# A change to a kernel

A Trainium2 kernel in raw Bass. Each change is traced through the code before it is run; then its result is given, and at the end why.

## The inputs

From the reference program:

~~~python
kernel_name = 'mk_conv_preact_d2_conv_nhwc128_r4_1607e8'
~~~

The reference program's inputs, by name, type and shape:

~~~text
x: float32 [1, 96, 96, 32]
L0_conv_mask: float32 [1, 96, 96]
L0_conv_ln_gamma: float32 [32]
L0_conv_ln_beta: float32 [32]
L0_conv_w_bias: float32 [4, 32]
L0_conv_wq: float32 [4, 32, 32]
L0_conv_wk: float32 [4, 32, 32]
L0_conv_wv: float32 [4, 32, 32]
L0_conv_wg: float32 [4, 32, 32]
L0_conv_bg: float32 [4, 32]
L0_conv_wo: float32 [32, 128]
L0_conv_bo: float32 [32]
L1_conv_mask: float32 [1, 96, 96]
L1_conv_ln_in_w: float32 [32]
L1_conv_ln_in_b: float32 [32]
L1_conv_a_g_w: float32 [32, 32]
L1_conv_a_g_b: float32 [32]
L1_conv_a_p_w: float32 [32, 32]
L1_conv_a_p_b: float32 [32]
L1_conv_b_g_w: float32 [32, 32]
L1_conv_b_g_b: float32 [32]
L1_conv_b_p_w: float32 [32, 32]
L1_conv_b_p_b: float32 [32]
L1_conv_g_w: float32 [32, 32]
L1_conv_g_b: float32 [32]
L1_conv_ln_out_w: float32 [32]
L1_conv_ln_out_b: float32 [32]
L1_conv_z_w: float32 [32, 32]
L1_conv_z_b: float32 [32]
~~~

## The kernel

This version passes the check below. Parts that the changes do not touch are left out, as marked.

~~~python
from contextlib import ExitStack
import concourse.bass as bass
from concourse import mybir
N = 96
C = 32
H = 4
HD = H * C
COPIES = 4
P = 128
TOKENS = N * N
GROUP = 4
BLOCKS = N // GROUP
GN = GROUP * N
CHUNKS = 4
CB = BLOCKS // CHUNKS
BODY = 8
SLOTS = 4
GATES = 3
VALUES = 2
PW = (GATES + VALUES) * C
BANK = 512
QUADS = BLOCKS // 4
FIRST_STACK = 4
STORES = 3
EPS = 1e-5
INF = 1e9
def triangle_kernel(nc, x, mask0, gamma0, beta0, w_bias, wq, wk, wv, wg, bg, wo, bo,
                    mask1, ln_in_w, ln_in_b, a_g_w, a_g_b, a_p_w, a_p_b, b_g_w, b_g_b, b_p_w, b_p_b,
                    g_w, g_b, ln_out_w, ln_out_b, z_w, z_b, out):
    f32 = mybir.dt.float32
    f32r = mybir.dt.float32r
    ALU = mybir.AluOpType
    ACT = mybir.ActivationFunctionType
    AX = mybir.AxisListType
    ctx = ExitStack()
    with ctx:
        def sb(name, shape, dt=f32):
            return ctx.enter_context(nc.sbuf_tensor(name, shape, dt))
        def sem(name):
            return ctx.enter_context(nc.semaphore(name))
        maps = sb("maps", [N, 3, BLOCKS, GROUP, C])
        xt = maps[:, 0]
        res = sb("res", [N, BLOCKS, GROUP, C])
        work = maps[:, 1]
        square = maps[:, 2]
        gate_sb = sb("gate_sb", [N, BLOCKS, GROUP, C])
        x_stack = sb("x_stack", [P, GROUP, BLOCKS, N], f32r)
        ident = sb("ident", [P, P])
# ... lines 49 to 69 left out
        gb = sb("gb", [P, 6])
# ... lines 71 to 82 left out
        members = sb("members", [P, GROUP])
# ... lines 84 to 88 left out
        tri_z = sb("tri_z", [P, GROUP, C])
        tri_b = sb("tri_b", [P, PW + C], f32r)
        rows_hi = sb("rows_hi", [2, PW + C], f32r)
        lo_row = sb("lo_row", [2, 1])
        ones_r = sb("ones_r", [P, N], f32r)
        stat = sb("stat", [P, QUADS + 6])
        tok = sb("tok", [N, 4, BLOCKS, GROUP])
# ... lines 96 to 106 left out
        v_sb = sb("v_sb", [P, 2, GROUP, HD])
        g_sb = sb("g_sb", [HD, 2, GROUP, N])
        o_sb = sb("o_sb", [HD, 2, GROUP, N])
        w_wide2 = g_sb.rearrange("p s f n -> p (s f n)")[:, 0:3 * C * GROUP].rearrange(
            "p (n c f) -> p n c f", n=3, f=GROUP)
        SHARED = max(3 * BLOCKS * N, 2 * C * N + BLOCKS * N)
# ... lines 113 to 117 left out
        x_parts = shared[:, BLOCKS * N:3 * BLOCKS * N].rearrange("p (t b j) -> p t b j", t=2, j=N)
        ab = shared[0:N, 0:2 * C * N].rearrange("k (t h i) -> k t h i", t=2, h=C)
        zn_t = shared[:, 2 * C * N:2 * C * N + BLOCKS * N].rearrange("p (b j) -> p b j", j=N)
        tn_t = zn_t
        blocks_t = square.rearrange("j b f c -> j (b f c)").rearrange("j (b c f) -> j b c f", c=C, f=GROUP)
        squared_d = work.rearrange("j b f c -> j (b f c)").rearrange("j (b c f) -> j b c f", c=C, f=GROUP)
        tri_t = xt
        mask_flat = maps[0:2 * GROUP].rearrange("p t b f c -> p (t b f c)").rearrange(
            "p (b n) -> p b n", b=BLOCKS)
        gates_ab, masked = (probs[:, 2 * t:2 * t + 2].rearrange("j s h k -> j s (h k)")[:, :, 0:GROUP * VALUES * C]
                            .rearrange("j s (f c) -> j s f c", f=GROUP) for t in range(2))
        bias_t = gate_sb[0:GROUP * H].rearrange("p b f c -> p (b f c)")[:, 0:BLOCKS * N].rearrange(
            "p (b j) -> p b j", j=N)
        banks = [ctx.enter_context(nc.psum_tensor(f"bank{n}", [P, BANK], f32)) for n in range(8)]
        bank_ug = banks[0]
        bank_v = banks[1]
        bank_w = banks[7]
# ... lines 135 to 145 left out
        dve_chain = sem("dve_chain")
# ... lines 147 to 165 left out
        var_ready = sem("var_ready")
        root_ready = sem("root_ready")
        centering_ready = sem("centering_ready")
        d_done = sem("d_done")
        d_squared = sem("d_squared")
        normed = sem("normed")
        centered = sem("centered")
        squared = sem("squared")
        tri_normed = sem("tri_normed")
        transposed = sem("transposed")
        x_t_ready = sem("x_t_ready")
        parts_ready = sem("parts_ready")
        stacked = sem("stacked")
        stacked_more = sem("stacked_more")
        bias_mm = sem("bias_mm")
# ... lines 181 to 203 left out
        block_t = sem("block_t")
        zn_ready = sem("zn_ready")
        proj_done = sem("proj_done")
        gates_ready = sem("gates_ready")
        ab_ready = sem("ab_ready")
        tri_done = sem("tri_done")
        tri_copied = sem("tri_copied")
        tn_ready = sem("tn_ready")
        z_done = sem("z_done")
        out_ready = sem("out_ready")
        stored = sem("stored")
        def row(v):
            return v.rearrange("(o c) -> o c", o=1)
        def need(eng, s, value):
            if not isinstance(value, int) or value > 0:
                eng.wait_ge(s, value)
# ... lines 220 to 222 left out
        S_AHEAD, T_BEHIND, PV_BEHIND = 2, 3, 4
        U_AHEAD = 3
        Y_AFTER = 2 * GROUP + 1
        STEPS = N - GROUP + Y_AFTER + 2
        def live(r, m):
            return 0 <= BODY * r + m < N if isinstance(r, int) else True
        def group(r, m):
            return r * (BODY // GROUP) + m // GROUP
        def par(m):
            return (m // GROUP) % 2
        def uses(r, m):
            return r + m // BODY + 1
        def run_steps(eng, step):
            for m in range(BODY):
                step(0, m)
            with eng.Fori(1, N // BODY - 2) as r:
                for m in range(BODY):
                    step(r, m)
            for s in range(N - 2 * BODY, STEPS):
                step(s // BODY, s % BODY)
        BIAS_AFTER = 3
        RAW_EARLY = 4
        def raw_bank(q, layer):
            return (q + 4 * layer) % 8
        PROJECT_AFTER = 3
        W_ALL = 3 * HD + H + 6 + C
        CONSTS = 4
        STAGED = 6
        ZEROED = 4
        WEIGHT_DMAS = 16 * (9 + len(norm_rows))
        WEIGHT2_DMAS = 16 * (3 + len(tri_weights) + len(tri_biases))
        block = ctx.enter_context(nc.Block())
        @block.sync
        def _(sp):
            for f in range(GROUP):
                sp.dma_start(xt[:, :, f, :],
                             x[0, f * BLOCKS:(f + 1) * BLOCKS].rearrange("b j c -> j b c")).then_inc(x_loaded[f], 16)
            for n, v in enumerate(norm_rows):
# ... lines 261 to 266 left out
            for n, v in enumerate(tri_biases):
                sp.dma_start(rows_in[:, n * C:(n + 1) * C], row(v).to_broadcast([2, C])).then_inc(weights2_loaded, 16)
            def stack(at, blocks, done):
                for k in range(COPIES):
                    sp.dma_start(x_stack[k * C:(k + 1) * C, :, bass.ds(at, blocks), :].bitcast(f32).rearrange("c f b j -> c f (b j)"),
                                 x_parts[:, k % 2, bass.ds(at, blocks), :].rearrange("p b j -> p (b j)")).then_inc(done, 16)
# ... lines 273 to 284 left out
            def stage(g, p):
                sp.dma_start(xs[:, p].bitcast(f32),
                             x_stack[:, :, bass.ds(g, 1), :].rearrange("p f b j -> p f (b j)").bitcast(f32)
                             ).then_inc(staged[p], 16)
                sp.dma_start(bias_lo[N:N + 2, p].bitcast(f32).rearrange("t f h k -> t f (h k)"),
                             mask_flat[:, bass.ds(g, 1), :]).then_inc(staged[p], 16)
                for t, split_done in enumerate((u_hi, u_lo)):
                    sp.wait_ge(split_done, g + 1)
                    for k in (2 * t, 2 * t + 1):
                        sp.dma_start(
                            u_st[k * C:(k + 1) * C, p].bitcast(f32).rearrange("c h f k -> c h (f k)"),
                            u_split[:, p, t].bitcast(f32)).then_inc(staged[p], 16)
            def step_sp(r, m):
                if m % GROUP or not live(r, m + GROUP):
                    return
                g = group(r, m) + 1
                need(sp, scores_done, GROUP * (g - 1))
                stage(g, par(m + GROUP))
                if m == 0 and live(r, BODY + GROUP * (FIRST_STACK - 2)):
                    need(sp, stacked_more, 16 * COPIES * r)
                    stack(2 * r + FIRST_STACK, 2, stacked_more)
# ... lines 306 to 318 left out
        def _(pool):
            pool.memset(ident[:, :], 0.0).then_inc(ident_zeroed, 1)
            pool.wait_ge(ident_zeroed, 1)
            pool.affine_select(out=ident[:, :], in_=ident[:, :], compare_op=ALU.not_equal, fill=1.0,
                               base=0, pattern=[[-1, P]], channel_multiplier=1).then_inc(ident_made, 1)
            pool.wait_ge(ident_made, 1)
            zeros = (probs_t[N:P, :, :, :], v_sb[N:P, :, :, :], bias_hi[N:P, :, :].bitcast(f32),
                     bias_lo[N:P, :, :, :, :].bitcast(f32))
            for n, at in enumerate(zeros):
                pool.memset(at, 0.0).then_inc(zeroed, 1)
                pool.wait_ge(zeroed, n + 1)
            pool.wait_ge(weights_loaded, WEIGHT_DMAS)
            over_heads = mask_v[:, None, :].to_broadcast([N, H, N])
            pool.tensor_scalar(mask_v[:, :], mask_in[:, :], -1.0, INF, ALU.add, ALU.mult).then_inc(mask_split, 1)
            pool.wait_ge(mask_split, 1)
            pool.tensor_copy(mask_parts[:, 0].bitcast(f32r), over_heads).then_inc(mask_split, 1)
            pool.wait_ge(mask_split, 2)
            pool.tensor_tensor(mask_parts[:, 1].bitcast(f32r), over_heads, mask_parts[:, 0],
                               ALU.subtract).then_inc(mask_split, 1)
            for f in range(GROUP):
                pool.wait_ge(x_loaded[f], 16)
            for n in range(CHUNKS):
                rows = slice(n * CB, (n + 1) * CB)
                pool.tensor_tensor(res[:, rows], xt[:, rows], bo_row[:, None, None, :].to_broadcast([N, CB, GROUP, C]),
                                   ALU.add).then_inc(biased, 1)
            def normalise(r, m):
                if not live(r, m):
                    return
                pool.wait_ge(rden_ready, BODY * r + m + 1)
                pool.tensor_tensor(probs[:, m % SLOTS], probs[:, m % SLOTS],
                                   rden[:, m, :].unsqueeze(2).to_broadcast([N, H, N]),
                                   ALU.mult).then_inc(probs_ready, 1)
            run_steps(pool, normalise)
        @block.scalar
        def _(act):
            act.dma_start(mask_in[:, :], mask0[0]).then_inc(weights_loaded, 16)
            act.dma_start(wq_in[:, :, :], wq.rearrange("h d c -> d h c")).then_inc(weights_loaded, 16)
            act.dma_start(wk_in[:, :, :], wk.rearrange("h d c -> d h c")).then_inc(weights_loaded, 16)
            act.dma_start(wv_in[:, :], wv.rearrange("h d c -> (h d) c")).then_inc(weights_loaded, 16)
            act.dma_start(wg_in[:, :], wg.rearrange("h d c -> (h d) c")).then_inc(weights_loaded, 16)
            act.dma_start(wb_in[:, :], w_bias).then_inc(weights_loaded, 16)
            act.dma_start(wo_in[:, :], wo).then_inc(weights_loaded, 16)
            act.dma_start(bg_col[:, :], bg.rearrange("h (d o) -> (h d) o", o=1)).then_inc(weights_loaded, 16)
            act.dma_start(bo_row[:, :], row(bo).to_broadcast([N, C])).then_inc(weights_loaded, 16)
            def raw_copy(q, layer):
                act.wait_ge(raw_transposed, QUADS * layer + q + 1)
                act.activation(raw_t[:, 4 * q:4 * q + 4].rearrange("p b j -> p (b j)"),
                               banks[raw_bank(q, layer)][:, 0:GN], ACT.Copy,
                               accum_out=stat[:, q:q + 1]).then_inc(raw_copied, 1)
            def load_table(n, function):
                act.activation(table[:, n:n + 1], ident[0:1, 0:1], function)
            def norm_front(layer):
                for q in range(layer and RAW_EARLY, QUADS):
                    raw_copy(q, layer)
                if not layer:
                    first_weights()
                act.wait_ge(mean_ready, layer + 1)
                act.activation(squares_t, raw_t, ACT.Square, bias=stat[:, QUADS + 1:QUADS + 2],
                               accum_out=stat[:, QUADS + 2:QUADS + 3]).then_inc(chan_squared, 1)
                if not layer:
                    first_copies()
                act.wait_ge(var_ready, 2 * layer + 1)
                act.activation(stat[:, QUADS + 4:QUADS + 5], stat[:, QUADS + 3:QUADS + 4],
                               ACT.Sqrt).then_inc(root_ready, 1)
                for q in range(QUADS):
                    act.wait_ge(d_done, QUADS * layer + q + 1)
                    act.activation(squared_d[:, 4 * q:4 * q + 4].rearrange("j b c f -> j (b c f)"),
                                   banks[q][0:N, :], ACT.Square).then_inc(d_squared, 1)
                    if not layer and q < GROUP:
                        second_diagonals(q)
                act.wait_ge(var_ready, 2 * layer + 2)
                act.activation(tok[:, 2], tok[:, 1], ACT.Sqrt).then_inc(root_ready, 1)
            def first_weights():
                act.wait_ge(weights_loaded, WEIGHT_DMAS)
                act.activation(wq_in[:, :, :], wq_in[:, :, :], ACT.Copy, scale=float(C) ** -0.5).then_inc(wq_scaled, 1)
                act.activation(w_wide[0:H], wb_in[:, :].unsqueeze(2).to_broadcast([H, C, GROUP]), ACT.Copy)
                act.activation(norm_wide[:, :, :], norm_in[:, :].unsqueeze(2).to_broadcast([6, C, GROUP]),
                               ACT.Copy).then_inc(widened, 1)
            def first_copies():
                act.wait_ge(prep_mm, 1)
                act.activation(w_all[:, :], bank_w[:, 0:W_ALL], ACT.Copy).then_inc(prep_copied, 1)
                act.wait_ge(weights2_loaded, WEIGHT2_DMAS)
                for n, w in enumerate((tri_in[:, :], tri_in2[:, :], wz_in[:, :])):
                    rows = w.shape[0]
                    act.activation(w_wide2[0:rows, n], w.unsqueeze(2).to_broadcast([rows, C, GROUP]),
                                   ACT.Copy).then_inc(widened, 1)
            def second_diagonals(f):
                of = members[:, f:f + 1]
                act.wait_ge(prep2_mm, 1)
                act.activation(tri_g[:, f, :], bank_w[:, 0:GATES * C], ACT.Copy, scale=of)
                act.activation(tri_v[:, f, :], bank_w[:, GATES * C:PW], ACT.Copy, scale=of)
                act.activation(tri_z[:, f, :], bank_w[:, PW:PW + C], ACT.Copy, scale=of)
                if f == GROUP - 1:
                    act.activation(mask1_t[:, :], bank_w[0:N, PW + C:PW + C + N], ACT.Copy).then_inc(prep2_copied, 1)
# ... lines 413 to 432 left out
            def high_part(g, p):
                act.wait_ge(u_done, g + 1)
                act.activation(u_split[:, p, 0], bank_ug[:, 0:GN], ACT.Copy).then_inc(u_hi, 1)
# ... lines 436 to 452 left out
            def gate_of(g, p):
                act.wait_ge(g_done, g + 1)
                act.activation(g_sb[:, p].rearrange("p i q -> p (i q)"), bank_ug[:, 0:GN], ACT.Tanh,
                               scale=0.5, bias=bg_half[:, 0:1]).then_inc(g_ready, 1)
# ... lines 457 to 469 left out
            def zn_copy(q):
                act.wait_ge(transposed, QUADS + q + 1)
                act.activation(zn_t[:, 4 * q:4 * q + 4, :].rearrange("p b j -> p (b j)"), banks[6 + q % 2][:, 0:GN],
                               ACT.Identity, scale=gb[:, 2:3], bias=gb[:, 3:4]).then_inc(zn_ready, 1)
            for q in range(PROJECT_AFTER + 1):
                zn_copy(q)
            for b in range(BLOCKS):
                if b and b % 4 == 0 and b // 4 + PROJECT_AFTER < QUADS:
                    zn_copy(b // 4 + PROJECT_AFTER)
                act.wait_ge(proj_done, 2 * b + 1)
                need(act, ab_ready, b - 1)
                gates = banks[b % 2][0:N, 0:GATES * HD].rearrange("p (f c) -> p f c", f=GROUP)
                act.activation(gates_ab[:, b % 2], gates[:, :, 0:2 * C], ACT.Sigmoid).then_inc(gates_ready, 1)
                act.activation(gate_sb[:, b], gates[:, :, 2 * C:3 * C], ACT.Sigmoid).then_inc(gates_ready, 1)
            for b in range(C // GROUP):
                act.wait_ge(tri_done, b + 1)
                act.activation(tri_t[:, :, :, b * GROUP:(b + 1) * GROUP].rearrange("p b f h -> p h f b"),
                               banks[4 + b % 4][0:N, 0:GN].rearrange("p (h f b) -> p h f b", h=GROUP, f=GROUP),
                               ACT.Copy).then_inc(tri_copied, 1)
            for n in range(CHUNKS):
                act.wait_ge(centered, n + 1)
                act.activation(square[:, n * CB:(n + 1) * CB], work[:, n * CB:(n + 1) * CB],
                               ACT.Square).then_inc(squared, 1)
            act.wait_ge(var_ready, 5)
            act.activation(tok[:, 2], tok[:, 1], ACT.Sqrt).then_inc(root_ready, 1)
        @block.vector
        def _(dve):
            chain = [0]
            def link(ins):
                chain[0] += 1
                ins.then_inc(dve_chain, 1)
                dve.wait_ge(dve_chain, chain[0])
            def split(dst, hi, src, lows):
                return dve.scalar_tensor_tensor(dst, hi.bitcast(f32), lows, src, ALU.mult, ALU.add)
            for k in range(COPIES):
# ... lines 505 to 522 left out
            def norm_front(src, layer):
                def by_channel(n):
                    return stat[:, QUADS + n:QUADS + n + 1]
                dve.wait_ge(raw_copied, QUADS * (layer + 1))
                dve.tensor_reduce(by_channel(0), stat[:, 0:QUADS], AX.X, ALU.add).then_inc(chan_total, 1)
                dve.wait_ge(chan_mm, 2 * layer + 1)
                dve.tensor_scalar(by_channel(1), bank_stat[:, 0:1], -1.0, None, ALU.mult).then_inc(mean_ready, 1)
                dve.wait_ge(mean_ready, layer + 1)
                dve.tensor_scalar(centered_t, raw_t, by_channel(1), None, ALU.add).then_inc(chan_centered, 1)
                dve.wait_ge(chan_mm, 2 * layer + 2)
                dve.tensor_scalar(by_channel(3), bank_stat[:, 1:2], EPS, None, ALU.add).then_inc(var_ready, 1)
                dve.wait_ge(root_ready, 2 * layer + 1)
                link(dve.reciprocal(by_channel(5), by_channel(4)))
                dve.tensor_scalar(centering_r[:, :, :], centering[:, :, :], by_channel(5), None,
                                  ALU.mult).then_inc(centering_ready, 1)
                if not layer:
                    weight_stacks()
                for q in range(QUADS):
                    at = slice(4 * q, 4 * q + 4)
                    dve.wait_ge(d_squared, QUADS * layer + q + 1)
                    ins = dve.tensor_reduce(tok[:, 0, at], squared_d[:, at].rearrange("j b c f -> j b f c"),
                                            AX.X, ALU.add)
                link(ins)
                inverse_root(2 * layer + 1)
                for q in range(QUADS):
                    at = slice(4 * q, 4 * q + 4)
                    dve.tensor_tensor(blocks_t[:, at], banks[q][0:N, :].rearrange("j (b c f) -> j b c f", c=C, f=GROUP),
                                      tok[:, 3, at].unsqueeze(2).to_broadcast([N, 4, C, GROUP]),
                                      ALU.mult).then_inc(normed, 1)
            def inverse_root(before):
                dve.tensor_scalar(tok[:, 1], tok[:, 0], 1.0 / C, EPS, ALU.mult, ALU.add).then_inc(var_ready, 1)
                dve.wait_ge(root_ready, before + 1)
                link(dve.reciprocal(tok[:, 3], tok[:, 2]))
            def weight_stacks():
                dve.wait_ge(prep_copied, 1)
                link(dve.tensor_copy(w_hi[:, :], w_all[:, 0:3 * HD]))
                for n, dst in enumerate((wa_st, wv_st, wg_st)):
                    to = dst[:, :] if n else dst[:, :].rearrange("p (c h) -> p h c", h=H)
                    hi, w = (t[:, n * HD:(n + 1) * HD] for t in (w_hi, w_all))
                    if not n:
                        hi, w = (v.rearrange("p (h c) -> p h c", h=H) for v in (hi, w))
                    split(to, hi, w, lo_w[:, 0:1]).then_inc(stacks_made, 1)
            def chunk(n):
                return slice(n * CB, (n + 1) * CB)
            def over_channels(v):
                return v.unsqueeze(3).to_broadcast([N, CB, GROUP, C])
            def layer_norm(src):
                for n in range(CHUNKS):
                    link(dve.tensor_reduce(tok[:, 3, chunk(n)], src[:, chunk(n)], AX.X, ALU.add))
                    link(dve.tensor_scalar(tok[:, 1, chunk(n)], tok[:, 3, chunk(n)], 1.0 / C, None, ALU.mult))
                    dve.tensor_tensor(work[:, chunk(n)], src[:, chunk(n)], over_channels(tok[:, 1, chunk(n)]),
                                      ALU.subtract).then_inc(centered, 1)
                for n in range(CHUNKS):
                    dve.wait_ge(squared, n + 1)
                    ins = dve.tensor_reduce(tok[:, 0, chunk(n)], square[:, chunk(n)], AX.X, ALU.add)
                link(ins)
                inverse_root(4)
                for n in range(CHUNKS):
                    dve.tensor_tensor(blocks_t[:, chunk(n)].rearrange("j b c f -> j b f c"), work[:, chunk(n)],
                                      over_channels(tok[:, 3, chunk(n)]), ALU.mult).then_inc(tri_normed, 1)
            norm_front(xt, 0)
            for b in range(QUADS):
                at = slice(4 * b, 4 * b + 4)
                dve.wait_ge(x_t_ready, b + 1)
                link(dve.tensor_copy(x_parts[:, 0, at, :].bitcast(f32r), x_t[:, at, :]))
                dve.tensor_tensor(x_parts[:, 1, at, :].bitcast(f32r), x_t[:, at, :], x_parts[:, 0, at, :],
                                  ALU.subtract).then_inc(parts_ready, 1)
            dve.wait_ge(weights2_loaded, WEIGHT2_DMAS)
            link(dve.tensor_copy(rows_hi[:, :], rows_in[:, :]))
            split(tri_b[0:2, :], rows_hi[:, :], rows_in[:, :], lo_row[:, 0:1]).then_inc(rows_split, 1)
            def low_part(g, p):
                dve.wait_ge(u_hi, g + 1)
                dve.tensor_tensor(u_split[:, p, 1], bank_ug[:, 0:GN], u_split[:, p, 0].bitcast(f32),
                                  ALU.subtract).then_inc(u_lo, 1)
# ... lines 597 to 606 left out
            def minus_max(r, m):
                dve.wait_ge(scores_done, BODY * r + m + 1)
                dve.tensor_reduce(neg_max[:, m % BODY, :],
                                  bank_s[m % 4][0:N, 0:H * N].rearrange("p (h k) -> p h k", h=H),
                                  AX.X, ALU.max, negate=True).then_inc(max_ready, 1)
# ... lines 612 to 652 left out
            for b in range(BLOCKS):
                dve.wait_ge(gates_ready, 2 * b + 1)
                link(dve.tensor_tensor(
                    masked[:, b % 2], gates_ab[:, b % 2],
                    mask1_t[:, :].rearrange("k (f b) -> k f b", f=GROUP)[:, :, b:b + 1]
                    .to_broadcast([N, GROUP, VALUES * C]), ALU.mult))
                dve.wait_ge(proj_done, 2 * b + 2)
                dve.tensor_tensor(
                    ab.rearrange("k t h (f b) -> k f (t h) b", f=GROUP)[:, :, :, b],
                    banks[2 + b % 2][0:N, 0:VALUES * HD].rearrange("p (f c) -> p f c", f=GROUP),
                    masked[:, b % 2], ALU.mult).then_inc(ab_ready, 1)
            dve.wait_ge(tri_copied, C // GROUP)
            layer_norm(tri_t)
            for b in range(QUADS):
                dve.wait_ge(block_t, b + 1)
                dve.tensor_scalar(tn_t[:, 4 * b:4 * b + 4, :].rearrange("p b j -> p (b j)"), banks[b % 4][:, 0:GN],
                                  gb[:, 4:5], gb[:, 5:6], ALU.mult, ALU.add).then_inc(tn_ready, 1)
            for b in range(QUADS):
                at = slice(4 * b, 4 * b + 4)
                dve.wait_ge(z_done, b + 1)
                link(dve.tensor_tensor(square[:, at], banks[4 + b % 4][0:N, :].rearrange("p (b f c) -> p b f c", f=GROUP, c=C),
                                       gate_sb[:, at], ALU.mult))
                dve.tensor_tensor(square[:, at], square[:, at], res[:, at], ALU.add).then_inc(out_ready, 1)
        @block.tensor
        def _(pe):
            pe.wait_ge(ident_made, 1)
            def fourfold(bank, at, w, moving):
                for k in range(COPIES):
                    mm = pe.matmul(bank[k * C:(k + 1) * C, at], w, moving, start=True, stop=True)
                return mm
            def wide(w):
                return w.rearrange("p c f -> p (c f)")
            def raw_transposes(src, q, layer):
                for n in range(4):
                    mm = pe.transpose(banks[raw_bank(q, layer)][:, n * N:(n + 1) * N],
                                      src[:, 4 * q + n].rearrange("j f c -> j (f c)"), ident[0:N, 0:N])
                mm.then_inc(raw_transposed, 1)
            def norm_front(src, layer):
                for q in range(layer and RAW_EARLY, QUADS):
                    raw_transposes(src, q, layer)
                mean = averaging[:, :, :].rearrange("p f c -> p (f c)")
                pe.wait_ge(chan_total, layer + 1)
                pe.matmul(bank_stat[:, 0:1], mean, stat[:, QUADS:QUADS + 1], start=True, stop=True).then_inc(chan_mm, 1)
                if not layer:
                    first_weights()
                pe.wait_ge(chan_squared, layer + 1)
                pe.matmul(bank_stat[:, 1:2], mean, stat[:, QUADS + 2:QUADS + 3],
                          start=True, stop=True).then_inc(chan_mm, 1)
                if not layer:
                    second_weights()
                pe.wait_ge(centering_ready, layer + 1)
                for q in range(QUADS):
                    for n in range(4):
                        mm = pe.matmul(banks[q][0:N, n * HD:(n + 1) * HD], centered_t[:, 4 * q + n, :],
                                       centering_r[:, :, :].rearrange("p c f -> p (c f)"), start=True, stop=True)
                    mm.then_inc(d_done, 1)
            def block_transposes(q, layer, read):
                pe.wait_ge(normed, QUADS * layer + q + 1)
                need(pe, read, q - 1)
                for n in range(4):
                    mm = pe.transpose(banks[6 + q % 2][:, n * N:(n + 1) * N],
                                      blocks_t[:, 4 * q + n].rearrange("p c f -> p (c f)"), ident[0:N, 0:N])
                mm.then_inc(transposed, 1)
            def first_weights():
                pe.wait_ge(weights_loaded, WEIGHT_DMAS)
                pe.wait_ge(wq_scaled, 1)
                for h in range(H):
                    fourfold(bank_w, slice(h * C, (h + 1) * C), wk_in[:, h, :], wq_in[:, h, :])
                fourfold(bank_w, slice(HD, 2 * HD), wv_in[:, :], ident[:, :])
                fourfold(bank_w, slice(2 * HD, 3 * HD), wg_in[:, :], ident[:, :])
                pe.wait_ge(widened, 1)
                pe.transpose(bank_w[:, 3 * HD:3 * HD + H], wide(w_wide[0:H]), ident[0:H, 0:H])
                pe.transpose(bank_w[:, 3 * HD + H:3 * HD + H + 6], wide(norm_wide[:, :, :]), ident[0:6, 0:6])
                pe.transpose(bank_w[:, 3 * HD + H + 6:W_ALL], wo_in[:, :], ident[0:C, 0:C]).then_inc(prep_mm, 1)
            def second_weights():
                pe.wait_ge(prep_copied, 1)
                for n, (at, rows) in enumerate(((0, HD), (HD, C), (HD + C, C))):
                    pe.wait_ge(widened, n + 2)
                    pe.transpose(bank_w[:, at:at + rows], wide(w_wide2[0:rows, n]), ident[0:rows, 0:rows])
                pe.transpose(bank_w[0:N, PW + C:PW + C + N], mask1_in[:, :], ident[0:N, 0:N]).then_inc(prep2_mm, 1)
# ... lines 733 to 748 left out
            def x_block(g):
                return x_stack[:, :, bass.ds(g, 1), :].rearrange("p f b j -> p f (b j)")
            def u_projection(g):
                need(pe, u_lo, g)
                need(pe, g_ready, g - 2)
                pe.matmul(bank_ug[:, 0:GN], wa_st[:, :], x_block(g), start=True, stop=True).then_inc(u_done, 1)
            def scores_of(r, m):
                g, p, i = group(r, m), par(m), m % GROUP
                if i == 0:
                    pe.wait_ge(staged[p], 16 * STAGED * uses(r, m))
                need(pe, exp_done, BODY * r + m - 3)
                scores = bank_s[m % 4][0:N, 0:H * N]
                pe.matmul(scores, xs[:, p, i, :], u_st[:, p, :, i, :], start=True, stop=False)
                pe.matmul(scores, ident_r[:, :], bias_hi[:, :, :].rearrange("p h k -> p (h k)"),
                          start=False, stop=False)
                pe.matmul(scores, ident_r[:, :], bias_lo[:, p, i].rearrange("p h k -> p (h k)"),
                          start=False, stop=True).then_inc(scores_done, 1)
# ... lines 766 to 835 left out
            def project(b):
                need(pe, gates_ready, 2 * b - 2)
                need(pe, ab_ready, b - 1)
                for bank, w, at, width in ((banks[b % 2], tri_g, 0, GATES * C),
                                           (banks[2 + b % 2], tri_v, GATES * C, VALUES * C)):
                    to = bank[0:N, 0:GROUP * width]
                    pe.matmul(to, ones_r[:, :], tri_b[:, None, at:at + width].to_broadcast([P, GROUP, width]),
                              start=True, stop=False)
                    pe.matmul(to, zn_t[:, b, :], w[:, :, :].rearrange("p f c -> p (f c)"),
                              start=False, stop=True).then_inc(proj_done, 1)
            pe.wait_ge(rows_split, 1)
            for q in range(QUADS + PROJECT_AFTER):
                if q < QUADS:
                    block_transposes(q, 1, zn_ready)
                if q >= PROJECT_AFTER:
                    pe.wait_ge(zn_ready, q - PROJECT_AFTER + 1)
                    for b in range(4 * (q - PROJECT_AFTER), 4 * (q - PROJECT_AFTER) + 4):
                        project(b)
            pe.wait_ge(ab_ready, BLOCKS)
            for b in range(C // GROUP):
                need(pe, tri_copied, b - 3)
                for n in range(GROUP):
                    h = b * GROUP + n
                    mm = pe.matmul(banks[4 + b % 4][0:N, n * N:(n + 1) * N], ab[:, 1, h, :], ab[:, 0, h, :],
                                   start=True, stop=True)
                mm.then_inc(tri_done, 1)
            for b in range(QUADS):
                pe.wait_ge(tri_normed, (4 * b + 3) // CB + 1)
                need(pe, tn_ready, b - 3)
                for n in range(4):
                    mm = pe.transpose(banks[b % 4][:, n * N:(n + 1) * N],
                                      blocks_t[:, 4 * b + n].rearrange("p c f -> p (c f)"), ident[0:N, 0:N])
                mm.then_inc(block_t, 1)
            for b in range(QUADS):
                pe.wait_ge(tn_ready, b + 1)
                need(pe, out_ready, b - 3)
                for n in range(4):
                    at = banks[4 + b % 4][0:N, n * HD:(n + 1) * HD]
                    pe.matmul(at, ones_r[:, :], tri_b[:, None, PW:PW + C].to_broadcast([P, GROUP, C]),
                              start=True, stop=False)
                    mm = pe.matmul(at, tn_t[:, 4 * b + n, :], tri_z[:, :, :].rearrange("p f c -> p (f c)"),
                                   start=False, stop=True)
                mm.then_inc(z_done, 1)
_INS = ["x", "L0_conv_mask", "L0_conv_ln_gamma", "L0_conv_ln_beta", "L0_conv_w_bias", "L0_conv_wq",
        "L0_conv_wk", "L0_conv_wv", "L0_conv_wg", "L0_conv_bg", "L0_conv_wo", "L0_conv_bo", "L1_conv_mask",
        "L1_conv_ln_in_w", "L1_conv_ln_in_b", "L1_conv_a_g_w", "L1_conv_a_g_b", "L1_conv_a_p_w",
        "L1_conv_a_p_b", "L1_conv_b_g_w", "L1_conv_b_g_b", "L1_conv_b_p_w", "L1_conv_b_p_b", "L1_conv_g_w",
        "L1_conv_g_b", "L1_conv_ln_out_w", "L1_conv_ln_out_b", "L1_conv_z_w", "L1_conv_z_b"]
def kernel(**inputs):
# ... lines 885 to 890 left out
    for name in _INS:
        a = _np.ascontiguousarray(inputs[name])
        arrays[f"in_{name}"] = a
        args.append(nc.dram_tensor(f"in_{name}", a.shape, _mybir.dt.from_np(a.dtype), kind="ExternalInput").ap())
    args.append(nc.dram_tensor("out_y", inputs["x"].shape, _mybir.dt.float32, kind="ExternalOutput").ap())
# ... lines 896 to 899 left out
~~~

## The check

Each version is built for the chip and then run in the instruction-level simulator with its race detector on. The run must end, and the outputs must be finite and agree with the reference within bounds. A version can fail by a data race, a semaphore race, a deadlock, NaN or inf, wrong values, a read of memory that it has not written, or a refusal by the build. The simulator fills memory that was never written with NaN and refuses most reads of bytes that still belong to an earlier tile.

## Change 1, to the kernel above

~~~diff
--- before.py
+++ after.py
@@ -20,6 +20,7 @@
 PW = (GATES + VALUES) * C
 BANK = 512
 QUADS = BLOCKS // 4
+TRI_BANKS = C // GROUP
 FIRST_STACK = 4
 STORES = 3
 EPS = 1e-5
@@ -121,7 +122,18 @@
         tn_t = zn_t
         blocks_t = square.rearrange("j b f c -> j (b f c)").rearrange("j (b c f) -> j b c f", c=C, f=GROUP)
         squared_d = work.rearrange("j b f c -> j (b f c)").rearrange("j (b c f) -> j b c f", c=C, f=GROUP)
-        tri_t = xt
+        def by_blocks(v):
+            return v.rearrange("j b f c -> j (b f c)").rearrange("j (b c f) -> j b c f", c=C, f=GROUP)
+        tri_t, tri_centered, tri_squares = by_blocks(xt), by_blocks(work), by_blocks(square)
+        tri_sums = o_sb[0:N].rearrange("j s f n -> j (s f n)")[:, 0:TRI_BANKS * N].rearrange(
+            "j (n t) -> j n t", n=TRI_BANKS)
+        free = g_sb.rearrange("p s f n -> p (s f n)")
+        z_const = free[0:N, 0:HD]
+        z_centering = free[:, HD:2 * HD]
+        z_scaled = free[:, 2 * HD:3 * HD]
+        z_centered = free[:, 3 * HD:4 * HD]
+        beta_wide = free[:, 4 * HD:4 * HD + N]
+        gate_const = v_sb[0:N].rearrange("j s i c -> j s (i c)").rearrange("j s (b f c) -> j s b f c", f=GROUP, c=C)
         mask_flat = maps[0:2 * GROUP].rearrange("p t b f c -> p (t b f c)").rearrange(
             "p (b n) -> p b n", b=BLOCKS)
         gates_ab, masked = (probs[:, 2 * t:2 * t + 2].rearrange("j s h k -> j s (h k)")[:, :, 0:GROUP * VALUES * C]
@@ -171,7 +183,12 @@
         normed = sem("normed")
         centered = sem("centered")
         squared = sem("squared")
-        tri_normed = sem("tri_normed")
+        z_prepared = sem("z_prepared")
+        z_prep_mm = sem("z_prep_mm")
+        z_prep_copied = sem("z_prep_copied")
+        gate_scaled = sem("gate_scaled")
+        const_gated = sem("const_gated")
+        root_inverted = sem("root_inverted")
         transposed = sem("transposed")
         x_t_ready = sem("x_t_ready")
         parts_ready = sem("parts_ready")
@@ -251,6 +268,12 @@
         ZEROED = 4
         WEIGHT_DMAS = 16 * (9 + len(norm_rows))
         WEIGHT2_DMAS = 16 * (3 + len(tri_weights) + len(tri_biases))
+        def z_bank(q):
+            return banks[4 + q] if q < 4 else banks[q - 2]
+        def scale_gates(eng, q):
+            at = slice(4 * q, 4 * q + 4)
+            return eng.tensor_tensor(gate_sb[:, at], gate_sb[:, at],
+                                     tok[:, 3, at].unsqueeze(3).to_broadcast([N, 4, GROUP, C]), ALU.mult)
         block = ctx.enter_context(nc.Block())
         @block.sync
         def _(sp):
@@ -349,6 +372,18 @@
                                    rden[:, m, :].unsqueeze(2).to_broadcast([N, H, N]),
                                    ALU.mult).then_inc(probs_ready, 1)
             run_steps(pool, normalise)
+            pool.wait_ge(z_prep_copied, 1)
+            for q in range(QUADS):
+                at = slice(4 * q, 4 * q + 4)
+                pool.wait_ge(gates_ready, 2 * (4 * q + 4))
+                constant = z_const.rearrange("j (f c) -> j f c", f=GROUP)[:, None, :, :].to_broadcast([N, 4, GROUP, C])
+                pool.tensor_tensor(gate_const[:, q % 2], gate_sb[:, at], constant, ALU.mult).then_inc(const_gated, 1)
+                pool.wait_ge(const_gated, 2 * q + 1)
+                pool.tensor_tensor(res[:, at], res[:, at], gate_const[:, q % 2], ALU.add).then_inc(const_gated, 1)
+                pool.wait_ge(const_gated, 2 * q + 2)
+            pool.wait_ge(root_inverted, 1)
+            for q in range(1, QUADS):
+                scale_gates(pool, q).then_inc(gate_scaled, 1)
         @block.scalar
         def _(act):
             act.dma_start(mask_in[:, :], mask0[0]).then_inc(weights_loaded, 16)
@@ -386,6 +421,10 @@
                                    banks[q][0:N, :], ACT.Square).then_inc(d_squared, 1)
                     if not layer and q < GROUP:
                         second_diagonals(q)
+                if layer:
+                    act.wait_ge(z_prep_mm, 1)
+                    act.activation(z_centered, bank_w[:, 0:HD], ACT.Copy)
+                    act.activation(z_const, bank_w[0:N, HD:2 * HD], ACT.Copy).then_inc(z_prep_copied, 1)
                 act.wait_ge(var_ready, 2 * layer + 2)
                 act.activation(tok[:, 2], tok[:, 1], ACT.Sqrt).then_inc(root_ready, 1)
             def first_weights():
@@ -481,15 +520,20 @@
                 gates = banks[b % 2][0:N, 0:GATES * HD].rearrange("p (f c) -> p f c", f=GROUP)
                 act.activation(gates_ab[:, b % 2], gates[:, :, 0:2 * C], ACT.Sigmoid).then_inc(gates_ready, 1)
                 act.activation(gate_sb[:, b], gates[:, :, 2 * C:3 * C], ACT.Sigmoid).then_inc(gates_ready, 1)
-            for b in range(C // GROUP):
+            for b in range(TRI_BANKS):
                 act.wait_ge(tri_done, b + 1)
-                act.activation(tri_t[:, :, :, b * GROUP:(b + 1) * GROUP].rearrange("p b f h -> p h f b"),
+                act.activation(tri_t[:, :, b * GROUP:(b + 1) * GROUP, :].rearrange("p b h f -> p h f b"),
                                banks[4 + b % 4][0:N, 0:GN].rearrange("p (h f b) -> p h f b", h=GROUP, f=GROUP),
                                ACT.Copy).then_inc(tri_copied, 1)
-            for n in range(CHUNKS):
-                act.wait_ge(centered, n + 1)
-                act.activation(square[:, n * CB:(n + 1) * CB], work[:, n * CB:(n + 1) * CB],
-                               ACT.Square).then_inc(squared, 1)
+            for q in range(QUADS):
+                act.wait_ge(block_t, q + 1)
+                act.activation(tn_t[:, 4 * q:4 * q + 4, :].rearrange("p b j -> p (b j)"), banks[q % 4][:, 0:GN],
+                               ACT.Copy).then_inc(tn_ready, 1)
+                n = q - 1
+                if 0 <= n < CHUNKS:
+                    act.wait_ge(centered, n + 1)
+                    act.activation(tri_squares[:, n * CB:(n + 1) * CB], tri_centered[:, n * CB:(n + 1) * CB],
+                                   ACT.Square).then_inc(squared, 1)
             act.wait_ge(var_ready, 5)
             act.activation(tok[:, 2], tok[:, 1], ACT.Sqrt).then_inc(root_ready, 1)
         @block.vector
@@ -537,6 +581,8 @@
                                   ALU.mult).then_inc(centering_ready, 1)
                 if not layer:
                     weight_stacks()
+                else:
+                    z_preparation()
                 for q in range(QUADS):
                     at = slice(4 * q, 4 * q + 4)
                     dve.wait_ge(d_squared, QUADS * layer + q + 1)
@@ -553,6 +599,12 @@
                 dve.tensor_scalar(tok[:, 1], tok[:, 0], 1.0 / C, EPS, ALU.mult, ALU.add).then_inc(var_ready, 1)
                 dve.wait_ge(root_ready, before + 1)
                 link(dve.reciprocal(tok[:, 3], tok[:, 2]))
+            def z_preparation():
+                dve.scalar_tensor_tensor(z_centering.rearrange("p (c f) -> p c f", f=GROUP),
+                                         members[:, None, :].to_broadcast([P, C, GROUP]), -1.0 / C,
+                                         ident[:, :].rearrange("p (c f) -> p c f", f=GROUP), ALU.mult, ALU.add)
+                dve.tensor_scalar(z_scaled, tri_z[:, :, :].rearrange("p f c -> p (f c)"), gb[:, 4:5], None, ALU.mult)
+                dve.tensor_copy(beta_wide, gb[:, 5:6].to_broadcast([P, N])).then_inc(z_prepared, 1)
             def weight_stacks():
                 dve.wait_ge(prep_copied, 1)
                 link(dve.tensor_copy(w_hi[:, :], w_all[:, 0:3 * HD]))
@@ -564,22 +616,29 @@
                     split(to, hi, w, lo_w[:, 0:1]).then_inc(stacks_made, 1)
             def chunk(n):
                 return slice(n * CB, (n + 1) * CB)
-            def over_channels(v):
-                return v.unsqueeze(3).to_broadcast([N, CB, GROUP, C])
-            def layer_norm(src):
+            def tri_deviations():
+                for n in range(TRI_BANKS):
+                    dve.wait_ge(tri_copied, n + 1)
+                    ins = dve.tensor_reduce(tri_sums[:, n].rearrange("j (b f) -> j b f", f=GROUP),
+                                            tri_t[:, :, n * GROUP:(n + 1) * GROUP, :].rearrange("j b c f -> j b f c"),
+                                            AX.X, ALU.add)
+                link(ins)
+                link(dve.tensor_reduce(tok[:, 3].rearrange("j b f -> j (b f)"), tri_sums.rearrange("j n t -> j t n"),
+                                       AX.X, ALU.add))
+                link(dve.tensor_scalar(tok[:, 1], tok[:, 3], 1.0 / C, None, ALU.mult))
                 for n in range(CHUNKS):
-                    link(dve.tensor_reduce(tok[:, 3, chunk(n)], src[:, chunk(n)], AX.X, ALU.add))
-                    link(dve.tensor_scalar(tok[:, 1, chunk(n)], tok[:, 3, chunk(n)], 1.0 / C, None, ALU.mult))
-                    dve.tensor_tensor(work[:, chunk(n)], src[:, chunk(n)], over_channels(tok[:, 1, chunk(n)]),
+                    mean = tok[:, 1, chunk(n)].unsqueeze(2).to_broadcast([N, CB, C, GROUP])
+                    dve.tensor_tensor(tri_centered[:, chunk(n)], tri_t[:, chunk(n)], mean,
                                       ALU.subtract).then_inc(centered, 1)
                 for n in range(CHUNKS):
                     dve.wait_ge(squared, n + 1)
-                    ins = dve.tensor_reduce(tok[:, 0, chunk(n)], square[:, chunk(n)], AX.X, ALU.add)
+                    ins = dve.tensor_reduce(tok[:, 0, chunk(n)],
+                                            tri_squares[:, chunk(n)].rearrange("j b c f -> j b f c"), AX.X, ALU.add)
                 link(ins)
-                inverse_root(4)
-                for n in range(CHUNKS):
-                    dve.tensor_tensor(blocks_t[:, chunk(n)].rearrange("j b c f -> j b f c"), work[:, chunk(n)],
-                                      over_channels(tok[:, 3, chunk(n)]), ALU.mult).then_inc(tri_normed, 1)
+                dve.tensor_scalar(tok[:, 1], tok[:, 0], 1.0 / C, EPS, ALU.mult, ALU.add).then_inc(var_ready, 1)
+                dve.wait_ge(root_ready, 5)
+                dve.reciprocal(tok[:, 3], tok[:, 2]).then_inc(root_inverted, 1)
+                dve.wait_ge(root_inverted, 1)
             norm_front(xt, 0)
             for b in range(QUADS):
                 at = slice(4 * b, 4 * b + 4)
@@ -661,16 +720,17 @@
                     ab.rearrange("k t h (f b) -> k f (t h) b", f=GROUP)[:, :, :, b],
                     banks[2 + b % 2][0:N, 0:VALUES * HD].rearrange("p (f c) -> p f c", f=GROUP),
                     masked[:, b % 2], ALU.mult).then_inc(ab_ready, 1)
-            dve.wait_ge(tri_copied, C // GROUP)
-            layer_norm(tri_t)
-            for b in range(QUADS):
-                dve.wait_ge(block_t, b + 1)
-                dve.tensor_scalar(tn_t[:, 4 * b:4 * b + 4, :].rearrange("p b j -> p (b j)"), banks[b % 4][:, 0:GN],
-                                  gb[:, 4:5], gb[:, 5:6], ALU.mult, ALU.add).then_inc(tn_ready, 1)
-            for b in range(QUADS):
-                at = slice(4 * b, 4 * b + 4)
-                dve.wait_ge(z_done, b + 1)
-                link(dve.tensor_tensor(square[:, at], banks[4 + b % 4][0:N, :].rearrange("p (b f c) -> p b f c", f=GROUP, c=C),
+            tri_deviations()
+            link(scale_gates(dve, 0))
+            for q in range(QUADS):
+                at = slice(4 * q, 4 * q + 4)
+                dve.wait_ge(z_done, q + 1)
+                if q:
+                    dve.wait_ge(gate_scaled, q)
+                else:
+                    dve.wait_ge(const_gated, 2 * QUADS)
+                link(dve.tensor_tensor(square[:, at],
+                                       z_bank(q)[0:N, :].rearrange("p (b f c) -> p b f c", f=GROUP, c=C),
                                        gate_sb[:, at], ALU.mult))
                 dve.tensor_tensor(square[:, at], square[:, at], res[:, at], ALU.add).then_inc(out_ready, 1)
         @block.tensor
@@ -706,9 +766,18 @@
                         mm = pe.matmul(banks[q][0:N, n * HD:(n + 1) * HD], centered_t[:, 4 * q + n, :],
                                        centering_r[:, :, :].rearrange("p c f -> p (c f)"), start=True, stop=True)
                     mm.then_inc(d_done, 1)
+                if layer:
+                    pe.wait_ge(z_prepared, 1)
+                    z_weights = tri_z[:, :, :].rearrange("p f c -> p (f c)")
+                    pe.matmul(bank_w[:, 0:HD], z_centering, z_scaled, start=True, stop=True)
+                    pe.matmul(bank_w[0:N, HD:2 * HD], ones_r[:, :],
+                              tri_b[:, None, PW:PW + C].to_broadcast([P, GROUP, C]), start=True, stop=False)
+                    pe.matmul(bank_w[0:N, HD:2 * HD], beta_wide, z_weights, start=False, stop=True).then_inc(z_prep_mm, 1)
             def block_transposes(q, layer, read):
                 pe.wait_ge(normed, QUADS * layer + q + 1)
                 need(pe, read, q - 1)
+                if layer and q == 1:
+                    pe.wait_ge(z_prep_copied, 1)
                 for n in range(4):
                     mm = pe.transpose(banks[6 + q % 2][:, n * N:(n + 1) * N],
                                       blocks_t[:, 4 * q + n].rearrange("p c f -> p (c f)"), ident[0:N, 0:N])
@@ -852,30 +921,28 @@
                     for b in range(4 * (q - PROJECT_AFTER), 4 * (q - PROJECT_AFTER) + 4):
                         project(b)
             pe.wait_ge(ab_ready, BLOCKS)
-            for b in range(C // GROUP):
+            for b in range(TRI_BANKS):
                 need(pe, tri_copied, b - 3)
                 for n in range(GROUP):
                     h = b * GROUP + n
                     mm = pe.matmul(banks[4 + b % 4][0:N, n * N:(n + 1) * N], ab[:, 1, h, :], ab[:, 0, h, :],
                                    start=True, stop=True)
                 mm.then_inc(tri_done, 1)
-            for b in range(QUADS):
-                pe.wait_ge(tri_normed, (4 * b + 3) // CB + 1)
-                need(pe, tn_ready, b - 3)
-                for n in range(4):
-                    mm = pe.transpose(banks[b % 4][:, n * N:(n + 1) * N],
-                                      blocks_t[:, 4 * b + n].rearrange("p c f -> p (c f)"), ident[0:N, 0:N])
-                mm.then_inc(block_t, 1)
-            for b in range(QUADS):
-                pe.wait_ge(tn_ready, b + 1)
-                need(pe, out_ready, b - 3)
-                for n in range(4):
-                    at = banks[4 + b % 4][0:N, n * HD:(n + 1) * HD]
-                    pe.matmul(at, ones_r[:, :], tri_b[:, None, PW:PW + C].to_broadcast([P, GROUP, C]),
-                              start=True, stop=False)
-                    mm = pe.matmul(at, tn_t[:, 4 * b + n, :], tri_z[:, :, :].rearrange("p f c -> p (f c)"),
-                                   start=False, stop=True)
-                mm.then_inc(z_done, 1)
+            pe.wait_ge(tri_copied, TRI_BANKS)
+            for q in range(QUADS + PROJECT_AFTER - 1):
+                if q < QUADS:
+                    need(pe, tn_ready, q - 3)
+                    for n in range(4):
+                        mm = pe.transpose(banks[q % 4][:, n * N:(n + 1) * N],
+                                          tri_t[:, 4 * q + n].rearrange("p c f -> p (c f)"), ident[0:N, 0:N])
+                    mm.then_inc(block_t, 1)
+                z = q - PROJECT_AFTER + 1
+                if z >= 0:
+                    pe.wait_ge(tn_ready, z + 1)
+                    for n in range(4):
+                        mm = pe.matmul(z_bank(z)[0:N, n * HD:(n + 1) * HD], tn_t[:, 4 * z + n, :], z_centered,
+                                       start=True, stop=True)
+                    mm.then_inc(z_done, 1)
 _INS = ["x", "L0_conv_mask", "L0_conv_ln_gamma", "L0_conv_ln_beta", "L0_conv_w_bias", "L0_conv_wq",
         "L0_conv_wk", "L0_conv_wv", "L0_conv_wg", "L0_conv_bg", "L0_conv_wo", "L0_conv_bo", "L1_conv_mask",
         "L1_conv_ln_in_w", "L1_conv_ln_in_b", "L1_conv_a_g_w", "L1_conv_a_g_b", "L1_conv_a_p_w",
~~~

### Trace

1. Hunks in order.
- `TRI_BANKS` = 32/4 = 8.
- Views: `tri_t`, `tri_centered` and `tri_squares` over maps 0, 1 and 2, as (b c f). `tri_sums` lies in `o_sb`, five `z_*`/`beta_wide` views lie in `g_sb`, and `gate_const` lies in `v_sb`.
- Semaphores: `tri_normed` goes. `z_prepared`, `z_prep_mm`, `z_prep_copied`, `gate_scaled`, `const_gated` and `root_inverted` come.
- `z_bank`: banks 4-7, then 2, 3. `scale_gates` rewrites `gate_sb` in place.
- Pool: folds a gated constant into `res`, then scales `gate_sb` quads 1-5.
- Scalar: copies bank 7 out, the new `tri_t` layout, raw `tn_t` copies, squares interleaved.
- Vector: `z_preparation`, `tri_deviations`, `scale_gates(dve, 0)`, a new final loop.
- Tensor: three preparation matmuls in bank 7, a guard in `block_transposes`, transposes of raw `tri_t` mixed with the z matmuls.

2. Sizes. `g_sb` has 2*4*96 = 768 floats per partition; the views end at 4*128 + 96 = 608. `o_sb` also has 768, and 8*96 = 768. Each half of `v_sb` has 4*128 = 512 = 4*4*32. No view runs out, and only views are added.

3. Are the preparation operands written? `z_preparation` reads `tri_z`, written by `second_diagonals` on ScalarE in layer 0. VectorE later waits `root_ready` 2, issued after those copies in ScalarE's FIFO. PE reads `tri_b` perhaps before `pe.wait_ge(rows_split, 1)`, but it waits `z_prepared`, incremented by a VectorE instruction later than the one that writes `tri_b`; the Trainium skill gives that queue as strict FIFO. The writers of `gb` and `members` are in left-out lines, and both names were already used by this code. The reads are covered as far as the printed lines go.

4. Is the algebra right? Rows of `tri_z` run as (c f). `z_centering` is identity minus `members[p, f]`/32, taken as membership of the same f. It is then symmetric, so the first matmul yields gamma-scaled weights with the channel mean removed. Applied to raw `tri_t`, this equals centring first. The constant is the bias through `ones_r` plus beta through `beta_wide`, shape [96, 128]. The final value is gate*rstd*z plus `res` plus gate*constant, so it agrees with the old form.

5. Bank 7. D matmuls take banks 0-5. The layer-1 raw transpose in bank 7 is q = 3, and its copy precedes `chan_total`, which PE has awaited. The accumulating group at columns 128-255 starts with start=True; the earlier group at columns 0-127 is complete, so clearing written-bits harms nothing. `block_transposes` q = 1 writes bank 7 after `z_prep_copied`. For q = 3 and q = 5, PE order carries that wait. Where `bank_stat` lies is left out, but its VectorE reads precede `centering_ready`. This place holds.

6. Could layer 1 deadlock? VectorE raises `centering_ready`, then `z_prepared`, with no wait between them. PE finishes D, then preparation. ScalarE squares, then waits `z_prep_mm` 1, then `var_ready` 4. VectorE's `inverse_root(3)` needs only `d_squared` first. There is no cycle.

7. The tail on PE. For q = 0..3 the transposes use banks 0-3, for q = 4, 5 banks 0, 1. At q = 4, `need(pe, tn_ready, 1)` covers the read of bank 0; at q = 5, `tn_ready` 2 covers bank 1. z = 0 at q = 2 writes bank 4 after all eight `tri_copied`. z = 4 writes bank 2 after `tn_ready` 5, past the copy of q = 2 there. z = 5 writes bank 3 after `tn_ready` 6. The last gate sigmoid, b = 23, reads bank 1 without VectorE awaiting its second increment, but `pe.wait_ge(tri_copied, TRI_BANKS)` follows it through ScalarE order. Banks are ordered.

8. ScalarE against VectorE. After `tri_copied` 8, VectorE produces `centered` 1..4 without waiting on `tn_ready`. ScalarE copies q = 0, then at q = 1..4 waits `centered` 1..4 and raises `squared` 1..4. VectorE then raises `var_ready` 5 (two per layer plus one), and ScalarE answers with `root_ready` 5. `tri_sums` reduces four channels per bank and then eight banks; the links stand between dependent reads. Counts meet.

9. Pool against `gate_sb`. Pool at q = 0 waits `gates_ready` 8 and then issues
`pool.tensor_tensor(gate_const[:, q % 2], gate_sb[:, at], constant, ALU.mult).then_inc(const_gated, 1)`.
This reads `gate_sb[:, 0:4]`. Its completion is first visible as `const_gated` 1. Pool's own rescaling of quads 1-5 comes after `pool.wait_ge(const_gated, 12)` at q = 5, so those reads are done before those writes.

10. Quad 0 is rescaled on VectorE instead: `link(scale_gates(dve, 0))` writes `gate_sb[:, 0:4]`. Is it behind Pool's read? Its preceding waits are `tri_copied`, `centered`/`squared`, `root_ready` 5 and `root_inverted` 1, raised by ScalarE and VectorE. Does any of these carry `const_gated`? ScalarE waits `tri_done`, `block_t`, `centered` and `var_ready`; PE waits `ab_ready`, `tri_copied` and `tn_ready`. None comes from Pool after the attention phase. VectorE's only printed wait on it is `dve.wait_ge(const_gated, 2 * QUADS)`, placed in the final loop after the scaling has been issued and linked. `gate_scaled` also comes later, and `root_inverted` runs from VectorE to Pool.

11. Could `gates_ready` order it? That orders ScalarE's write before both parties, but not Pool's read before VectorE's write. In ordinary timing Pool reads quad 0 many blocks earlier, yet the Trainium skill says that engines run independently and meet only through semaphores. Same bytes, one read and one write on different engines, no path: an unordered write after read on every schedule. A late Pool would multiply rstd into the constant.

12. Remaining places. `res` is rewritten by Pool after `z_prep_copied`, which follows the layer-1 transposes, and VectorE reads it after `const_gated` 12. `gate_const` slots alternate with waits on every Pool instruction. `tok[:, 3]` is read by Pool after `root_inverted`. New VectorE ops with two SBUF inputs start all of them at partition 0, and Pool touches no PSUM. Nothing else fails.

13. Weighing: the arithmetic, banks and counts hold. The one fault is Pool's read of `gate_sb[:, 0:4]` against VectorE's in-place scaling, whose covering wait comes one step too late. Values would probably still come out right, so the race detector should be the first to object: a data race is forecast.

Verdict before the run: it fails with a data race (chance of passing: 8 in 100).

### Result

The version failed with a data race.

~~~text
RaceCondition: Single-core race (core 0)
WRITE(gate_sb) without proper synchronization with prior op READ(gate_sb) which is Pool instruction #115, but this WRITE is only synchronized with Pool instructions through #114.
Prior Instruction I-393 :  PL TensorTensor wait:S[gates_ready]>=8 out=[dt.float32@v_sb_set:[[1024, 96], [1, 512]]] in=[dt.float32@gate_sb_set:[[3072, 96], [1, 512]], dt.float32@g_sb_set:[[768, 96], [0, 4], [1, 128]]] op=AluOpType.mult  update:S[const_gated]++1
Current Instruction I-1681 : DVE TensorTensor wait:S[root_inverted]>=1 out=[dt.float32@gate_sb_set:[[3072, 96], [1, 512]]] in=[dt.float32@gate_sb_set:[[3072, 96], [1, 512]], dt.float32@tok_set+288:[[384, 96], [1, 16], [0, 32]]] op=AluOpType.mult  update:S[dve_chain]++1
~~~

## Trying a fix

Step 10 found this fault: Pool #115 (I-393) reads `gate_sb` quad 0, while DVE I-1681, covered only through #114, overwrites it. A repair must order `link(scale_gates(dve, 0))` after `const_gated` 1; the final loop keeps its count of 12 for `res`.

~~~diff
--- before.py
+++ after.py
@@ -722,4 +722,5 @@
                     masked[:, b % 2], ALU.mult).then_inc(ab_ready, 1)
             tri_deviations()
+            dve.wait_ge(const_gated, 1)
             link(scale_gates(dve, 0))
             for q in range(QUADS):
~~~

Count 1 of `const_gated` is raised by the read named in the message, so the overwrite now follows it. Later increments come after Pool's own wait for 1, so the count is unambiguous. No cycle arises: Pool reaches that increment from `z_prep_copied` and `gates_ready` 8, neither needing this write. Quads 1-5 stay ordered by Pool's waits and `gate_scaled`. The remaining risk is a fault in the last loop or in left-out lines that the stop concealed. Chance of passing: 90 in 100.

The patched version passed the check.

The run confirms that the one wait closes the race and that no further fault was behind it in the simulator; the patched version was not run on a chip. The patch cures the fault with no more order than needed: count 1 covers just the quad 0 read, so the scaling need not follow Pool's later gate reads and `res` additions. Nothing of the change is given up, and the printed code shows no second place to mend.

## Why change 1 failed

The deciding rule is the Trainium skill's overview: engines run independently and synchronise only through semaphores. An in-place write therefore needs a semaphore path from every other engine's earlier read of those bytes.

Before the change no such path was needed here: in the printed lines, `gate_sb` was not rewritten after the sigmoid, and VectorE was its reader.

On a chip the same exposure exists: a late Pool would fold the reciprocal root into the constant. How often that happens is not run.

The trace in hindsight. Steps 9 and 10 decided it, and their finding holds: together they place the read, the write and the wait that comes too late. Step 10 slips in listing `centered` among VectorE's waits, since VectorE raises it and ScalarE waits on it; the missing path from Pool is unaffected.

Recounted: 24 blocks make six quads, Pool's last `const_gated` wait is 12, its first `gates_ready` wait is 8, and `var_ready` reaches 5. The 608 and 768 float totals and the bank rotation also hold.

The patched version supports the clearances of bank 7, the tail banks and the counts, in the simulator only. Step 3 rests on left-out writers of `gb` and `members`; step 5 leaves the place of `bank_stat` open. The remark in step 13 that values would probably come out right is not run.

To carry over. When an in-place update is divided between engines, check that each engine's write waits for every other engine's earlier read of its own part; a wait placed after the first write does not cover it.
